# A change to a kernel

A Trainium2 kernel in raw Bass. Each change is traced through the code before it is run; then its result is given, and at the end why.

## The inputs

The reference program's inputs, by name, type and shape:

~~~text
x: float32 [8, 512, 256]
cond_256: float32 [8, 64]
cond_64: float32 [8, 64]
L0_cond_input_basis: float32 [64, 256]
L0_cond_mode_to_rank: float32 [64, 64]
L0_cond_output_basis: float32 [64, 256]
L0_ffn_router_w: float32 [256, 8]
L0_ffn_w1: float32 [8, 256, 512]
L0_ffn_w2: float32 [8, 512, 256]
L1_cond_q_right: float32 [4, 64]
L1_cond_spectral_gate: float32 [1, 1, 1, 64]
L1_ffn_wqkv: float32 [2, 256, 1536]
L1_ffn_q_scale: float32 [2, 64]
L1_ffn_k_scale: float32 [2, 64]
L1_ffn_wo: float32 [2, 512, 256]
L1_ffn_ln_g: float32 [2, 256]
L1_ffn_ln_b: float32 [2, 256]
L1_ffn_w1: float32 [2, 256, 1364]
L1_ffn_b1: float32 [2, 1364]
L1_ffn_w2: float32 [2, 682, 256]
L1_ffn_b2: float32 [2, 256]
~~~

## The kernel

This version passes the check below. Parts that the changes do not touch are left out, as marked.

~~~python
from contextlib import ExitStack
import concourse.bass as bass
from concourse import mybir
from concourse.alu_op_type import AluOpType as ALU
import numpy as np
F32 = mybir.dt.float32
BF16 = mybir.dt.bfloat16
U32 = mybir.dt.uint32
ACT = mybir.ActivationFunctionType
AX = mybir.AxisListType
P = 128
B, T, D = 8, 512, 256
DC = D // P
NW = T // P
K = 64
E, F = 8, 512
FC = F // P
TOP = 2
G = TOP * NW
TILES = TOP * B * T // P + E
PAIRS = TILES // 2
CH = B * NW
MW = K + E
N_MADE = 19
L = 2
H, DH = 8, 64
INNER = H * DH
IC = INNER // P
HID = D * 4 * 2 // 3
HJ = [P] * ((HID - P // 2) // P) + [(HID - P // 2) % P, P // 2]
NJ = len(HJ)
AT = [sum(HJ[:j]) for j in range(NJ)]
FULL = NJ - 2
GATE_AT = [HID + HJ[-1] + AT[j] for j in range(NJ - 1)] + [HID]
MASKED = -1.0e30
LN_EPS = 1e-5
NORM_FLOOR = 1e-24
LN_SHIFT = 2.0 ** 20
class Counter:
    def __init__(self, start=None):
        self.n = dict(start or {})
    def take(self, name, k):
        v = self.n.get(name, 0)
        self.n[name] = v + k
        return v
def window_start(s, l, w):
    return [dict(kind=kind, s=s, l=l, w=w) for kind in ("qkv", "rope", "square_sum", "norm", "turn")]
ORDERS = [line.split() for line in """
# ... lines 49 to 52 left out
""".strip().split("\n")]
def attention_steps(s, l, after, before=None):
    out = []
    for w in range(NW):
        following = window_start(s, l, w + 1) if w + 1 < NW else window_start(*after, 0) if after else []
        following = {x["kind"]: x for x in following}
        for name in ORDERS[w]:
# ... lines 60 to 65 left out
            if name.endswith("'"):
                at_ = (s, l, w - 1) if w else before and (*before, NW - 1)
            if at_:
                out.append(dict(kind=kind, s=at_[0], l=at_[1], w=at_[2], **(dict(g=int(g)) if g else {})))
    if after is None:
        for name in ORDERS[0]:
            if name.endswith("'"):
# ... lines 73 to 75 left out
def ffn_steps(s, l):
    def st(kind, **kw):
        return dict(kind=kind, s=s, l=l, **kw)
    out = [st("wo", c=c) for c in range(DC)] + [st("mean"), st("var"), st("hnorm")]
    out += [st("gate", j=j) for j in range(NJ)] + [st("gelu")]
    out += [st("value", j=j) for j in range(NJ - 1)] + [st("down", c=c) for c in range(DC)]
    return out
def load_steps(s):
    return [dict(kind="load", s=s), dict(kind="rotate", s=s)]
def pick_steps(s):
    return [dict(kind="pick", s=s, k=k) for k in range(TOP)]
def out_steps(s):
    return [dict(kind="out", s=s)]
FFN_AT = [4, 8, 12, 17, 17, 20, 20, 23, 26, 26, 28, 28, 33, 33, 33, 33, 35, 41, 49]
TAIL_AT = [18, 47, 60]
LOAD_AT = [8, 17, 26, 40]
VECTOR_LATER = dict(down=-2, fin=-3, hnorm=-2, mean=-2, out=-3, rr=1, score=-1, square_sum=-1, turn_p=-1, value=-1, var=-3, wo=-1)
SCALAR_LATER = dict(gate=1, gelu=6, load=1, mean=2, qkv=3, score=4, turn=1, var=3)
def own_order(steps, later):
    at = sorted(range(len(steps)), key=lambda n: (n + later.get(steps[n]["kind"], 0), n))
    return [steps[n] for n in at]
def place(attention, other, where):
    out, j = [], 0
    upto = before_next(attention)
    for i, x in enumerate(attention):
        while j < len(other) and min(where[j], upto) <= i:
            out.append(other[j])
            j += 1
        out.append(x)
    return out + other[j:]
def before_next(attention):
    found = [i for i, x in enumerate(attention) if x["kind"] == "qkv" and x["w"] == 0]
    return found[-1] if found else len(attention)
def head_of(g, hh):
    return 4 * (g // 2) + g % 2 + 2 * hh
USES = dict(qkv=3, turn=2, turn_r=1, wo=1, mean=1, var=1, gate=1, value=1, down=1, load=DC, rotate=DC, out=NW)
# ... lines 112 to 141 left out
    def section(att, after, before, other, where):
        return place(attention_steps(*att, after, before), other, where)
# ... lines 144 to 148 left out
    def front(picks):
        return (section((1, 0), (0, 1), (0, 0), ffn_steps(0, 0), ffn_at)
                + section((0, 1), (1, 1), (1, 0), picks + ffn_steps(1, 0), [0] * len(picks) + ffn_at))
# ... lines 152 to 161 left out
def build(nc, x, cond_256, cond_64, L0_cond_input_basis, L0_cond_mode_to_rank, L0_cond_output_basis,
# ... lines 163 to 166 left out
    NP = 3
    USE, WIN, GRP, FFN, OUTS = per["use"], per["win_qkv"], per["grp_pv"], per["ffn"], per["outs"]
    LOADS = per["load"]
    assert per["pick"] == LOADS
    assert USE % NP == 0 and WIN % 4 == 0 and GRP % 4 == 0
    ITER = B // 2
    hid_d = nc.dram_tensor("hid_rows", [P * CH, K], F32, kind="Internal").ap()
    w1p_d = nc.dram_tensor("w1_folded", [E * K, F], F32, kind="Internal").ap()
    slots_y = nc.dram_tensor("slots_y", [TILES * P, D], F32, kind="Internal").ap()
    SY = slots_y.rearrange("(u a p) d -> u p a d", p=P, a=2)
    x1 = nc.dram_tensor("x_after_moe", [B, P, NW, D], F32, kind="Internal").ap()
    with ExitStack() as whole:
        def scope(stack):
            return (lambda name, shape, dt=F32: stack.enter_context(nc.sbuf_tensor(name, shape, dt)),
                    lambda name, shape, dt=F32: stack.enter_context(nc.psum_tensor(name, shape, dt)),
                    lambda name: stack.enter_context(nc.semaphore(name)))
        sb, _, sem = scope(whole)
        ident = sb("ident", [P, P])
        mean_w = sb("mean_w", [P, P])
        ident_bf = sb("ident_bf", [P, P], BF16)
# ... lines 187 to 205 left out
        loaded = sem("loaded")
        small_b = sem("small_b")
        XROW = x.rearrange("b (w p) d -> b p w d", p=P)
        experts = ExitStack()
        sb_e = lambda name, shape, dt=F32: experts.enter_context(nc.sbuf_tensor(name, shape, dt))
        w1m = sb_e("w1m", [P, E, DC, F])
        w2m = sb_e("w2m", [P, E, FC, D])
        tile_w1 = sb_e("tile_w1", [1, TILES], U32)
        idx = sb_e("idx", [P, TILES], U32)
        tile_expert = sb_e("tile_expert", [1, TILES], U32)
        with ExitStack() as st:
            sb, ps, sem = scope(st)
            rw = sb("rw", [P, DC, E])
            basis = sb("basis", [K, D])
            basisT = sb("basisT", [P, DC, K])
            raw = sb("raw", [K, K])
            rawT = sb("rawT", [K, K])
            outb = sb("outb", [K, D])
            outbT = sb("outbT", [P, DC, K])
            c256 = sb("c256", [P, B])
            c64 = sb("c64", [K, B])
            aug = sb("aug", [K, 2 * K])
            row = sb("row", [K, 2 * K])
            below = sb("below", [K, K])
            small = sb("small", [K, 16])
            UT = sb("UT", [K, K])
            mtrT = sb("mtrT", [K, K])
            prod = sb("prod", [K, K])
            srow = sb("srow", [K, 1])
            cs = sb("cs", [K, B])
            base = sb("base", [K, MW])
            qr = sb("qr", [P, 4])
            nql = sb("nql", [P, 4])
            nqr = sb("nqr", [P, 4])
            ql = sb("ql", [P, 4])
            gate = sb("gate", [P, 1])
            ss = sb("ss", [P, 8])
            sq8 = sb("sq8", [P, 2, B])
            Lm = sb("Lm", [P, 4, 4])
            Rm = sb("Rm", [P, 4, 4])
            coef = sb("coef", [P, 4, 4])
            cterm = sb("cterm", [P, 4, 4])
            rtab = sb("rtab", [P, 4, NW, DH])
            sc = sb("sc", [P, L, 4, DH])
# ... lines 250 to 262 left out
            earlier = sb("earlier", [P, P], BF16)
# ... lines 264 to 267 left out
            sizes = [2 * B // 2 * MW, B // 2 * MW], [CH * E, CH * E] + [CH] * 6 + [B * G] * 3 + [TILES]
            starts = [[sum(of[:k]) for k in range(len(of))] for of in sizes]
            parts = [[late[i][:, a:a + n_] for a, n_ in zip(starts[i], sizes[i])] for i in range(2)]
            Z = parts[0][0][0:K, :].rearrange("p (a j n) -> p a j n", a=2, n=MW)
            M = parts[0][1].rearrange("p (j n) -> p j n", n=MW)
# ... lines 273 to 300 left out
            pb = ps("pb", [P, 512])
            rk = ps("rk", [P, 512])
            lnb_b = xb[:, 0, :]
            turn_bank = [tb, [xb[:, 2, :], xb[:, 3, :]]]
            proj_bank = [pb, xb[:, 1, :]]
            tok_bank = [xb[:, b, :] for b in range(4)] + [tb[0], tb[1], pb, rk]
            basis_in = sem("basis_in")
            small_in = sem("small_in")
            small_late = sem("small_late")
            made = sem("made")
            pe_prep = sem("pe_prep")
            v_prep = sem("v_prep")
            p_prep = sem("p_prep")
            a_prep = sem("a_prep")
            x_in = [sem(f"x_in{i}") for i in range(3)]
            x_full = sem("x_full")
            x_copied = sem("x_copied")
            proj_full = sem("proj_full_r")
            projT_done = sem("projT_done")
            w1p_full = sem("w1p_full")
            w1p_copied = sem("w1p_copied")
            w1p_stored = [sem(f"w1p_stored{i}") for i in range(4)]
            lnb_full = sem("lnb_full")
            UT_full = sem("UT_full")
            UT_copied = sem("UT_copied")
            mtr_full = sem("mtr_full")
            mtr_copied = sem("mtr_copied")
            z_ready = sem("z_ready")
            m_full = sem("m_full")
            m_ready = sem("m_ready")
            tok_full = sem("tok_full")
            lg_taken = sem("lg_taken")
            hid_taken = sem("hid_taken")
            hid_stored = sem("hid_stored")
            hits_ready = sem("hits_ready")
            gap_done = sem("gap_done")
            exp_done = sem("exp_done_a")
            totals_full = sem("totals_full")
            totals_ready = sem("totals_ready")
            count_full = sem("count_full")
            spread_ready = sem("spread_ready")
            rank_full = sem("rank_full")
            hot_ready = sem("hot_ready")
            hot_used = sem("hot_used")
            chunk_copied = sem("chunk_copied")
            N_SMALL = 8
            N_LATE = 16
            PREP_QN = 5
            N_POOL = 28
            ROUND = 1.5 * 2.0 ** 23
            with nc.Block() as block:
                @block.sync
                def _(sp):
                    n = [0, 0]
                    def small_load(dst, src, what=small_in):
                        sp.dma_start(dst, src, allow_slow_non_contiguous=True).then_inc(what, 16)
                        n[what is small_late] += 1
                    def load_x(b):
                        sp.dma_start(xin[b % 3][:, :, :], XROW[b]).then_inc(x_in[b % 3], 16)
                    sp.dma_start(raw[:, :], L0_cond_mode_to_rank).then_inc(basis_in, 16)
                    sp.dma_start(basis[:, :], L0_cond_input_basis).then_inc(basis_in, 16)
                    sp.dma_start(outb[:, :], L0_cond_output_basis).then_inc(basis_in, 16)
                    for b in range(3):
                        load_x(b)
                    for half in range(2):
                        small_load(c256[half * K:(half + 1) * K, :], cond_256.rearrange("b k -> k b"))
                        small_load(qr[half * K:(half + 1) * K, :], L1_cond_q_right.rearrange("q k -> k q"))
                        small_load(gate[half * K:(half + 1) * K, :],
                                   L1_cond_spectral_gate.rearrange("a b c k -> k (a b c)"))
                    small_load(c64[:, :], cond_64.rearrange("b k -> k b"))
                    small_load(rw[:, :, :], L0_ffn_router_w.rearrange("(c p) e -> p c e", p=P))
                    def load_w1(e):
                        sp.dma_start(w1m[:, e, :, :], L0_ffn_w1[e].rearrange("(c p) f -> p c f", p=P)
                                     ).then_inc(expert_w1, 16)
# ... lines 375 to 391 left out
                    small_load(b2[:, :, :], L1_ffn_b2.rearrange("l (c p) -> p l c", p=P), small_late)
                    assert n == [N_SMALL, N_LATE], n
                    for e in range(E):
                        sp.dma_start(w2m[:, e, :, :], L0_ffn_w2[e].rearrange("(c p) d -> p c d", p=P)
                                     ).then_inc(expert_w2, 16)
                    for l in range(L):
                        src = L1_ffn_w1[l].rearrange("(c p) n -> p c n", p=P)
                        for to, at_, n_ in ((0, 0, HID), (HID, HID + AT[-1], HJ[-1]), (HID + HJ[-1], HID, AT[-1])):
                            sp.dma_start(w1[:, l, :, to:to + n_], src[:, :, at_:at_ + n_]).then_inc(layer_weights, 16)
                    for l in range(L):
                        sp.dma_start(wqkv[:, l, :, :], L1_ffn_wqkv[l].rearrange("(c p) n -> p c n", p=P)
# ... lines 403 to 417 left out
                def _(pool):
                    pool.memset(ident[:, :], 0.0).then_inc(made, 1)
                    pool.memset(ones[:, :], 1.0).then_inc(made, 1)
                    pool.memset(below[:, :], 0.0).then_inc(made, 1)
                    pool.memset(mask[:, :, :], 0.0).then_inc(made, 1)
                    pool.memset(earlier[:, :], 1.0).then_inc(made, 1)
# ... lines 424 to 446 left out
                    def pool_step(ins):
                        n[0] += 1
                        ins.then_inc(p_prep, 1)
                        pool.wait_ge(p_prep, n[0])
# ... lines 451 to 463 left out
                    QN = n[0]
# ... lines 465 to 473 left out
                    W_, X_, Y_, Z_ = 0, 1, 2, 3
# ... lines 475 to 509 left out
                    pool_step(pool.tensor_copy(offset[:, :], off_i[:, :]))
                    assert n[0] == N_POOL, n[0]
                    pool.wait_ge(small_late, 16 * N_LATE)
                    for l in range(L):
                        for kind in range(4):
                            last = pool.tensor_tensor(tabs[:, l, kind, :, :], rtab[:, kind, :, :],
                                                   sc[:, l, kind, :].unsqueeze(1).to_broadcast([P, NW, DH]), ALU.mult)
                @block.tensor
                def _(pe):
# ... lines 519 to 521 left out
                    def done(mm):
                        n[0] += 1
                        mm.then_inc(pe_prep, 1)
                    done(pe.matmul(rk[0:K, 0:K], raw[:, :], raw[:, :], start=True, stop=True))
                    done(pe.transpose(pb[0:K, 0:K], raw[:, :], ident[0:K, 0:K]))
                    for c in range(DC):
                        pe.transpose(tb[0][:, c * K:(c + 1) * K], outb[:, c * P:(c + 1) * P], ident[0:K, 0:K])
                    for c in range(DC):
                        mm = pe.transpose(tb[1][:, c * K:(c + 1) * K], basis[:, c * P:(c + 1) * P], ident[0:K, 0:K])
                    done(mm)
                    assert n[0] == 3
                    def turn_x(b, c):
                        pe.wait_ge(x_in[b % 3], 16 * (b // 3) + 16)
                        if b >= 2:
                            pe.wait_ge(x_copied, DC * (b - 2) + c + 1)
                        for w in range(NW):
                            mm = pe.transpose(turn_bank[b % 2][c][:, w * P:(w + 1) * P],
                                              xin[b % 3][:, w, c * P:(c + 1) * P], ident[:, :])
                        mm.then_inc(x_full, 1)
                    def proj(b, c):
                        if c == 0:
                            pe.wait_ge(x_copied, DC * b + DC)
                            if b >= 2:
                                pe.wait_ge(projT_done, b - 1)
                        half = slice(b % 2 * K, b % 2 * K + K)
                        mm = pe.matmul(proj_bank[b % 2][half, :], basisT[:, c, :], xT[b % 2][:, c, :],
                                       start=(c == 0), stop=(c == DC - 1))
                        if c == DC - 1:
                            mm.then_inc(proj_full, 1)
                    def fold(e, c):
                        if c == 0:
                            pe.wait_ge(expert_w1, 16 * E)
                            pe.wait_ge(projT_done, B)
                            if e >= 2:
                                pe.wait_ge(w1p_copied, e - 1)
                        mm = pe.matmul(proj_bank[e % 2][0:K, :], outbT[:, c, :], w1m[:, e, c, :],
                                       start=(c == 0), stop=(c == DC - 1))
                        if c == DC - 1:
                            mm.then_inc(w1p_full, 1)
                    def router_product():
                        for c in range(DC):
                            mm = pe.matmul(lnb_b[0:K, K:K + E], outbT[:, c, :], rw[:, c, :],
                                           start=(c == 0), stop=(c == DC - 1))
                        mm.then_inc(lnb_full, 1)
                    beside = [(turn_x, 0, 0), (turn_x, 0, 1)]
                    for b in range(B):
                        if b + 1 < B:
                            beside += [(turn_x, b + 1, 0), (turn_x, b + 1, 1)]
                        beside += [(proj, b, 0), (proj, b, 1)]
                    beside += [(fold, e, c) for e in range(E) for c in range(DC)]
                    for k in range(K):
                        pe.wait_ge(v_prep, 3 + 3 * k)
                        pe.matmul(rk[0:K, k:K + k + 1], ident[0:K, k:k + 1].to_broadcast([K, K]), aug[:, k:K + k + 1],
                                  start=True, stop=True).then_inc(pe_prep, 1)
                        if k >= 4 and beside:
                            do, which, c = beside.pop(0)
                            do(which, c)
                    assert not beside
                    pe.wait_ge(small_in, 16 * N_SMALL)
                    router_product()
                    base_v = 3 + 3 * K
                    pe.wait_ge(v_prep, base_v)
                    pe.transpose(rk[0:K, 0:K], aug[:, K:2 * K], ident[0:K, 0:K]).then_inc(UT_full, 1)
                    pe.wait_ge(UT_copied, 1)
                    pe.wait_ge(w1p_copied, E)
                    pe.matmul(pb[0:K, 0:K], UT[:, :], rawT[:, :], start=True, stop=True).then_inc(mtr_full, 1)
                    pe.wait_ge(z_ready, 1)
                    for par in range(2):
                        mm = pe.matmul(xb[par * K:(par + 1) * K, 0, 0:B // 2 * MW], mtrT[:, :],
                                       Z[:, par, :, :].rearrange("p j n -> p (j n)"), start=True, stop=True)
                    mm.then_inc(m_full, 1)
                    pe.wait_ge(m_ready, 1)
                    for j in range(B // 2):
                        for w in range(NW):
                            for par in range(2):
                                half = slice(par * K, par * K + K)
                                mm = pe.matmul(tok_bank[2 * j + par][:, w * MW:(w + 1) * MW],
                                               projT[half, j, w * P:(w + 1) * P], M[half, j, :], start=True, stop=True)
                                if w == NW - 1:
                                    mm.then_inc(tok_full, 1)
                    all_hits = hits[:, :, :, :, :].rearrange("p b k w e -> p (b k w) e")
                    pe.wait_ge(hits_ready, 1)
                    pe.wait_ge(hid_taken, 3)
                    for e in range(E):
                        mm = pe.matmul(xb[0:K, 1, e:e + 1], all_hits[:, :, e], ones_bf[:, 0:1], start=True, stop=True)
                    mm.then_inc(totals_full, 1)
                    ranks = xb[:, 0, :]
                    pe.matmul(ranks, earlier[:, :], all_hits.rearrange("p g e -> p (g e)"), start=True, stop=False)
                    pe.wait_ge(totals_ready, 1)
                    pe.matmul(xb[:, 1, 2 * E:3 * E], ones_bf[0:K, :], totals[:, :], start=True, stop=True
                              ).then_inc(count_full, 1)
                    pe.wait_ge(spread_ready, 1)
                    pe.matmul(ranks, ones_bf[0:K, :], spread[:, :, :].rearrange("p g e -> p (g e)"),
                              start=False, stop=True).then_inc(rank_full, 1)
                    for b in range(B):
                        pe.wait_ge(hot_ready, b + 1)
                        for g in range(G):
                            mm = pe.matmul(xb[:, 2, 0:2 * TILES], hot_row[b % 2][:, :, g],
                                           hot_id[b % 2][:, :, :, g].rearrange("p a t -> p (a t)"),
                                           start=(b == 0 and g == 0), stop=(b == B - 1 and g == G - 1))
                        mm.then_inc(hot_used, 1)
                @block.vector
                def _(v):
                    n = [0]
                    def step(ins):
                        n[0] += 1
                        ins.then_inc(v_prep, 1)
                        v.wait_ge(v_prep, n[0])
                    v.wait_ge(made, N_MADE)
                    v.wait_ge(pe_prep, 3)
                    v.tensor_copy(rawT[:, :], pb[0:K, 0:K])
                    v.tensor_copy(basisT[:, :, :], tb[1][:, 0:DC * K].rearrange("p (c k) -> p c k", c=DC))
                    v.tensor_copy(outbT[:, :, :], tb[0][:, 0:DC * K].rearrange("p (c k) -> p c k", c=DC))
                    v.tensor_copy(aug[:, K:2 * K], ident[0:K, 0:K])
                    step(v.tensor_scalar(prod[:, :], ident[0:K, 0:K], 1e-4, None, ALU.mult))
                    step(v.tensor_tensor(aug[:, 0:K], rk[0:K, 0:K], prod[:, :], ALU.add))
                    v.tensor_copy(base[:, 0:K], ident[0:K, 0:K])
                    step(v.memset(small[:, :], 0.0))
                    for k in range(K):
                        step(v.tensor_scalar(small[:, 1:2], aug[:, k:k + 1], below[:, k:k + 1], None, ALU.mult))
                        live = slice(k, K + k + 1)
                        v.wait_ge(pe_prep, 3 + k + 1)
                        v.reciprocal(small[:, 0:1], rk[0:K, k:k + 1])
                        step(v.tensor_scalar(row[:, live], rk[0:K, live], small[:, 1:2], None, ALU.mult))
                        step(v.scalar_tensor_tensor(aug[:, live], row[:, live], small[:, 0:1], aug[:, live],
                                                    ALU.mult, ALU.add))
                    step(v.tensor_tensor(row[:, 0:K], aug[:, 0:K], ident[0:K, 0:K], ALU.mult))
                    step(v.tensor_reduce(small[:, 2:3], row[:, 0:K], AX.X, ALU.add))
                    v.wait_ge(UT_full, 1)
                    v.tensor_copy(UT[:, :], rk[0:K, 0:K]).then_inc(UT_copied, 1)
                    v.wait_ge(lnb_full, 1)
                    v.tensor_copy(base[:, K:MW], lnb_b[0:K, K:K + E])
                    v.wait_ge(a_prep, 4)
                    step(v.tensor_scalar(small[:, 5:6], small[:, 4:5], small[:, 4:5], small[:, 2:3],
                                         ALU.mult, ALU.mult))
                    step(v.tensor_scalar(small[:, 6:7], small[:, 5:6], -0.5, 1.5, ALU.mult, ALU.add))
                    v.wait_ge(mtr_full, 1)
                    step(v.tensor_tensor(prod[:, :], pb[0:K, 0:K], rawT[:, :], ALU.mult))
                    v.tensor_copy(mtrT[:, :], pb[0:K, 0:K])
                    step(v.tensor_reduce(small[:, 9:10], prod[:, :], AX.X, ALU.add))
                    step(v.tensor_scalar(small[:, 7:8], small[:, 9:10], 0.0, 2.0, ALU.is_ge, ALU.mult))
                    step(v.tensor_scalar(small[:, 8:9], small[:, 7:8], -1.0, small[:, 6:7], ALU.add, ALU.mult))
                    step(v.tensor_scalar(srow[:, :], small[:, 8:9], small[:, 4:5], None, ALU.mult))
                    step(v.tensor_scalar(cs[:, :], c64[:, :], srow[:, 0:1], None, ALU.mult))
                    for par in range(2):
                        last = v.tensor_tensor(Z[:, par, :, :],
                                               base[:, :].unsqueeze(1).to_broadcast([K, B // 2, MW]),
                                               cs[:, par:B:2].unsqueeze(2).to_broadcast([K, B // 2, MW]), ALU.mult)
                    last.then_inc(z_ready, 1)
                    v.wait_ge(m_full, 1)
                    for par in range(2):
                        half = slice(par * K, par * K + K)
                        last = v.tensor_tensor(M[half, :, :],
                                               xb[half, 0, 0:B // 2 * MW].rearrange("p (j n) -> p j n", j=B // 2),
                                               c256[half, par:B:2].unsqueeze(2).to_broadcast([K, B // 2, MW]), ALU.mult)
                    last.then_inc(m_ready, 1)
                    for b in range(B):
# ... lines 679 to 685 left out
                    def best(of, k, biggest):
                        step(v.tensor_reduce(biggest[:, :], of[:, :, :], AX.X, ALU.max))
                        step(v.tensor_tensor(top[:, :, :], of[:, :, :], biggest[:, :].unsqueeze(2).to_broadcast(by_chunk),
                                             ALU.is_equal))
                        step(v.tensor_tensor(top[:, :, :], top[:, :, :], rev[:, :].unsqueeze(1).to_broadcast(by_chunk),
                                             ALU.mult))
                        step(v.tensor_reduce(first_of[:, :], top[:, :, :], AX.X, ALU.max))
                        return v.tensor_tensor(
                            hits[:, :, k, :, :], top[:, :, :].rearrange("p (b w) e -> p b w e", b=B),
                            first_of[:, :].rearrange("p (b w) -> p b w", b=B).unsqueeze(3).to_broadcast([P, B, NW, E]),
                            ALU.is_equal)
                    step(best(lg, 0, m1))
# ... lines 698 to 700 left out
                    best(lg, 1, m2).then_inc(hits_ready, 1)
                    v.tensor_tensor(gap[:, :], m2[:, :], m1[:, :], ALU.subtract).then_inc(gap_done, 1)
                    v.wait_ge(totals_full, 1)
                    v.tensor_copy(totals[:, :], xb[0:K, 1, 0:E]).then_inc(totals_ready, 1)
                    v.wait_ge(totals_ready, 1)
                    v.tensor_tensor(spread[:, :, :], earlier[0:K, 0:K].unsqueeze(2).to_broadcast([K, K, E]),
                                    totals[:, :].unsqueeze(1).to_broadcast([K, K, E]), ALU.mult).then_inc(spread_ready, 1)
                    v.wait_ge(count_full, 1)
                    step(v.tensor_copy(count[:, :], xb[:, 1, 2 * E:3 * E]))
                    step(v.tensor_tensor(over[:, :, :], count[:, :].unsqueeze(2).to_broadcast([P, E, CH]),
                                         limit[:, :].unsqueeze(1).to_broadcast([P, E, CH]), ALU.is_gt))
                    step(v.tensor_reduce(tiles[:, :], over[:, :, :], AX.X, ALU.add))
                    step(v.tensor_tensor(behind[:, :, :], below_e[:, :, :],
                                         tiles[:, :].unsqueeze(1).to_broadcast([P, E, E]), ALU.mult))
# ... lines 715 to 729 left out
                    for b in range(B):
# ... lines 731 to 736 left out
                        step(v.tensor_tensor(hot_tile[:, :, :], iota_r[:, 0:TILES, :],
                                             tile_bf[:, b, :].unsqueeze(1).to_broadcast([P, TILES, 8]), ALU.is_equal))
                        v.tensor_scalar(hot_id[b % 2][:, 0, :, :], hot_tile[:, :, :], part[:, 0:1], None, ALU.mult)
                        v.tensor_tensor(
                            hot_id[b % 2][:, 1, :, :], hot_tile[:, :, :],
                            chunk[:, b, :, :].rearrange("p k w -> p (k w)").unsqueeze(1).to_broadcast([P, TILES, 8]),
                            ALU.mult).then_inc(hot_ready, 1)
                    tt_ = [1, TILES, E]
                    step(v.tensor_tensor(tile_a[:, :, :], offset[0:1, :].unsqueeze(2).to_broadcast(tt_),
                                         begin[0:1, :].unsqueeze(1).to_broadcast(tt_), ALU.is_ge))
                    step(v.tensor_reduce(tile_f[:, :], tile_a[:, :, :], AX.X, ALU.add))
                    v.tensor_scalar(tile_expert[:, :], tile_f[:, :], -1.0, None, ALU.add)
                    v.tensor_scalar(tile_w1[:, :], tile_f[:, :], -1.0, float(K), ALU.add, ALU.mult)
                    v.wait_ge(chunk_copied, 1)
# ... lines 751 to 753 left out
                    step(v.tensor_scalar(den[:, :], eg[:, :], 1.0, 2.0, ALU.add, ALU.mult))
                    step(v.reciprocal(den[:, :], den[:, :]))
                    wk = wts[:, :, :].rearrange("p b (k w) -> p b k w", k=TOP)
                    dn = den[:, :].rearrange("p (b w) -> p b w", b=B)
# ... lines 758 to 760 left out
                def _(a):
                    for l in range(L):
                        for side in range(2):
                            f = side * HID
                            a.dma_start(b1raw[:, l, side, 0:FULL],
                                        L1_ffn_b1[l, f:f + FULL * P].rearrange("(j p) -> p j", p=P),
                                        allow_slow_non_contiguous=True).then_inc(small_b, 16)
                            for j in range(FULL, NJ):
                                a.dma_start(b1raw[0:HJ[j], l, side, j:j + 1],
                                            L1_ffn_b1[l, f + AT[j]:f + AT[j] + HJ[j]].rearrange("(p o) -> p o", o=1),
                                            allow_slow_non_contiguous=True).then_inc(small_b, 16)
                    a.preload_act_table_set("natural_log_exp_and_others")
                    def copy_x(b, c):
                        a.wait_ge(x_full, b * DC + c + 1)
                        if b >= 2:
                            a.wait_ge(proj_full, b - 1)
                        a.copy(xT[b % 2][:, c, :], turn_bank[b % 2][c][:, :]).then_inc(x_copied, 1)
                    def copy_proj(b):
                        half = slice(b % 2 * K, b % 2 * K + K)
                        a.wait_ge(proj_full, b + 1)
                        a.copy(projT[half, b // 2, :], proj_bank[b % 2][half, :]).then_inc(projT_done, 1)
                    for c in range(DC):
                        copy_x(0, c)
                    for b in range(B):
                        if b + 1 < B:
                            for c in range(DC):
                                copy_x(b + 1, c)
                        copy_proj(b)
                        if b == 2:
                            a.wait_ge(p_prep, PREP_QN)
                            a.activation(ss[:, 2:4], ss[:, 0:2], ACT.Ln).then_inc(a_prep, 1)
                            a.wait_ge(a_prep, 1)
                            a.activation(ss[:, 2:4], ss[:, 2:4], ACT.Exp, scale=-0.5).then_inc(a_prep, 1)
                    for e in range(E):
                        a.wait_ge(w1p_full, e + 1)
                        if e >= 4:
                            a.wait_ge(w1p_stored[e % 4], 16 * (e // 4))
                        a.copy(w1p[e % 4], proj_bank[e % 2][0:K, :]).then_inc(w1p_copied, 1)
                        a.wait_ge(w1p_copied, e + 1)
                        a.dma_start(w1p_d[e * K:(e + 1) * K, :], w1p[e % 4]).then_inc(w1p_stored[e % 4], 16)
                    base_v = 3 + 3 * K
                    a.wait_ge(v_prep, base_v + 2)
                    a.activation(small[:, 3:4], small[:, 2:3], ACT.Ln).then_inc(a_prep, 1)
                    a.wait_ge(a_prep, 3)
                    a.activation(small[:, 4:5], small[:, 3:4], ACT.Exp, scale=-0.5).then_inc(a_prep, 1)
                    for b in range(B):
                        a.wait_ge(lg_taken, b + 1)
                        a.copy(hidtok[:, b * NW:(b + 1) * NW, :],
                               tok_bank[b][:, 0:NW * MW].rearrange("p (w n) -> p w n", w=NW)[:, :, 0:K]
                               ).then_inc(hid_taken, 1)
                    a.wait_ge(gap_done, 1)
                    a.activation(eg[:, :], gap[:, :], ACT.Exp).then_inc(exp_done, 1)
                    a.wait_ge(hot_used, B)
                    a.copy(chunk_sum[:, :], xb[:, 2, TILES:2 * TILES]).then_inc(chunk_copied, 1)
        with ExitStack() as st:
            sb, ps, sem = scope(st)
            NB = 6
            hx = [sb(f"hx{i}", [P, 2, K]) for i in range(NB)]
            w1x = [sb(f"w1x{i}", [P, F]) for i in range(NB)]
            xs = [sb(f"xs{i}", [P, P]) for i in range(2)]
            tanh = [sb(f"tanh{i}", [P, FC, P]) for i in range(2)]
            hT = [sb(f"hT{i}", [P, 2, FC, P]) for i in range(2)]
            yt = [sb(f"yt{i}", [P, 2, D]) for i in range(NB)]
# ... lines 824 to 837 left out
            def wait_done(eng, s, value):
                if not (isinstance(value, int) and value <= 0):
                    eng.wait_ge(s, value)
            def pairs_walk(eng, one):
                with eng.Fori(0, PAIRS // NB - 1) as i:
                    for k in range(NB):
                        one(i * NB + k, k, i, PAIRS)
                for k in range(NB):
                    one(PAIRS - NB + k, k, PAIRS // NB - 1, NB - k)
            with nc.Block() as block:
                @block.sync
                def _(sp):
                    def fetch(u, k):
                        for par in range(2):
                            row_ = sp.value_load(tile_w1[0:1, bass.ds(u * 2 + par, 1)], min_val=0, max_val=(E - 1) * K)
                            sp.dma_start(w1x[k][par * K:(par + 1) * K, :], w1p_d[bass.ds(row_, K), :]).then_inc(w1_in[k], 16)
# ... lines 854 to 856 left out
                    def one(u, k, i, left):
                        sp.wait_ge(y_copied, u * 2 + 3)
                        sp.dma_start(SY[u], yt[k][:, :, :]).then_inc(y_stored[k], 16)
                        if left > NB:
                            fetch(u + NB, k)
# ... lines 862 to 865 left out
                def _(pool):
                    for u in range(PAIRS):
                        if u >= NB:
                            pool.wait_ge(x_full, u - NB + 1)
                        for par in range(2):
                            t = 2 * u + par
                            pool.indirect_dma_start(
                                out=hx[u % NB][:, par, :], out_offset=None, in_=hid_d,
                                in_offset=bass.IndirectOffsetOnAxis(ap=idx[:, t:t + 1], axis=0)
                            ).then_inc(pair_in[u % NB], 16)
                @block.tensor
                def _(pe):
                    def turn_x(u, k, n):
                        pe.wait_ge(pair_in[k], n * 32 + 32)
                        wait_done(pe, xs_done, u)
                        pe.transpose(xb[:, :], hx[k][:, :, :].rearrange("p a r -> p (a r)"), ident[:, :]).then_inc(x_full, 1)
                    def up(u, k, n):
                        pe.wait_ge(w1_in[k % NB], n * 32 + 32)
                        pe.wait_ge(xs_done, u + 1)
                        for j in range(FC):
                            for par in range(2):
                                half = slice(par * K, par * K + K)
                                mm = pe.matmul(ub[k % 2][par][:, j, :], w1x[k % NB][half, j * P:(j + 1) * P],
                                               xs[k % 2][half, :], start=True, stop=True)
                        mm.then_inc(u_full, 1)
                    def down(u, k):
                        for par in range(2):
                            e = pe.value_load(tile_expert[0:1, bass.ds(u * 2 + par, 1)], min_val=0, max_val=E - 1)
                            pe.wait_ge(h_done, u * 2 + (par + 1))
                            if par == 0:
                                pe.wait_ge(y_copied, u * 2 + 1)
                            for j in range(FC):
                                mm = pe.matmul(yb[par][:, 0:D], hT[k % 2][:, par, j, :],
                                               w2m[:, bass.ds(e, 1), j, :].rearrange("p o d -> p (o d)"),
                                               start=(j == 0), stop=(j == FC - 1))
                            mm.then_inc(y_full, 1)
                    def one(u, k, i, left):
                        if left > 2:
                            turn_x(u + 2, (k + 2) % NB, i + (k + 2) // NB)
                        if left > 1:
                            up(u + 1, k + 1, i + (k + 1) // NB)
                        down(u, k)
# ... lines 908 to 917 left out
                    def silu(u, k):
                        for par in range(2):
                            v.wait_ge(tanh_done, u * 2 + (par + 1))
                            v.scalar_tensor_tensor(hT[k % 2][:, par, :, :], tanh[par][:, :, :], 1.0, ub[k % 2][par][:, :, :],
                                                   ALU.add, ALU.mult).then_inc(h_done, 1)
                    def one(u, k, i, left):
                        if left > 1:
                            silu(u + 1, k + 1)
                        v.wait_ge(y_full, u * 2 + 2)
                        v.wait_ge(y_stored[k], i * 16 + 16)
                        v.tensor_copy(yt[k][:, 1, :], yb[1][:, 0:D]).then_inc(y_copied, 1)
# ... lines 929 to 933 left out
                    def copy_x(u, k):
                        a.wait_ge(x_full, u + 1)
                        a.copy(xs[k % 2][:, :], xb[:, :]).then_inc(xs_done, 1)
                    def act(u, k):
                        a.wait_ge(u_full, u + 1)
                        for par in range(2):
                            wait_done(a, h_done, u * 2 + (par - 1))
                            a.activation(tanh[par][:, :, :], ub[k % 2][par][:, :, :], ACT.Tanh, scale=0.5
                                         ).then_inc(tanh_done, 1)
                    def one(u, k, i, left):
                        if left > 2:
                            copy_x(u + 2, k + 2)
                        if left > 1:
                            act(u + 1, k + 1)
                        a.wait_ge(y_full, u * 2 + 1)
                        a.wait_ge(y_stored[k], i * 16 + 16)
                        a.copy(yt[k][:, 0, :], yb[0][:, 0:D]).then_inc(y_copied, 1)
# ... lines 951 to 955 left out
        with ExitStack() as st:
# ... lines 957 to 1032 left out
            def at(count, i, per_body, mul=1, add=0):
                return i * (per_body * mul) + (count * mul + add)
            def wait(eng, s, value):
                if not (isinstance(value, int) and value <= 0):
                    eng.wait_ge(s, value)
            def wait_taken(eng, u, i):
                eng.wait_ge(proj_taken[u % NP], at(u // NP, i, USE // NP, 1, 1))
            def wait_full(eng, u, i):
                eng.wait_ge(proj_full, at(u, i, USE, 1, 1))
                return pj[u % NP]
            def xs(s, c, t0=0, n=T):
                return xT[s][:, c, 1 - c + t0:1 - c + t0 + n]
            def walk(eng, one, later):
                for st in own_order(first, later):
                    one(st, 0)
                with eng.Fori(0, ITER - 1) as i:
                    for st in own_order(body, later):
                        one(st, i)
                for st in own_order(last, later):
                    one(st, ITER - 1)
            def move_p(eng, copy, st, i):
                g = st["grp"]
                n = 2 if st["w"] else 1
                eng.wait_ge(pt_full, at(g, i, GRP, 1, 1))
                wait(eng, pv_done, at(g, i, GRP, 1, -3))
                copy(pT[:, g % 4, :, 0:n, :], pt[g % 2][:, :, 0:n, :]).then_inc(pt_taken[g % 2], 1)
            with nc.Block() as block:
                @block.sync
                def _(sp):
                    def fetch(n):
                        sp.dma_start(x1tok[:, :, :], XROW[n]).then_inc(loaded, 16)
                    def fetch_again(n):
                        sp.dma_start(x1out[:, :, :], x1[n]).then_inc(reloaded, 16)
# ... lines 1066 to 1094 left out
                def _(pe):
# ... lines 1096 to 1105 left out
                    def bank(u, i):
                        wait(pe, proj_taken[u % NP], at(u // NP, i, USE // NP))
                        return pj[u % NP]
                    def one(st, i):
# ... lines 1110 to 1203 left out
                        elif kind == "mean":
                            pe.wait_ge(xsum_ready, at(st["ffn"], i, FFN, 1, 1))
                            o = bank(u, i)
                            pe.matmul(o[:, :], mean_w[:, :], xsq[:, 0, :], start=True, stop=True).then_inc(proj_full, 1)
                        elif kind == "var":
                            pe.wait_ge(var_in, at(st["ffn"], i, FFN, 1, 1))
                            o = bank(u, i)
                            pe.matmul(o[:, :], mean_w[:, :], xsq[:, 0, :], start=True, stop=True).then_inc(proj_full, 1)
                        elif kind in ("gate", "value"):
                            j = st["j"]
# ... lines 1214 to 1353 left out
                def _(v):
# ... lines 1355 to 1362 left out
                    def one(st, i):
# ... lines 1364 to 1392 left out
                        elif kind == "square_sum":
# ... lines 1394 to 1399 left out
                            v.wait_ge(summed, at(win, i, WIN, 1, 1))
                            v.tensor_scalar(ss[:, :], ss[:, :], NORM_FLOOR, None, ALU.max).then_inc(floored, 1)
                        elif kind == "norm":
                            win = st["win"]
                            v.wait_ge(added, at(win, i, WIN, 1, 1))
                            v.wait_ge(norm_ready, at(win, i, WIN, 1, 1))
                            v.tensor_tensor(
                                roped[:, :, :].rearrange("p k (h d) -> p (k h) d", h=H),
                                direct[:, :, :].rearrange("p k (h d) -> p (k h) d", h=H),
                                rn[:, :].unsqueeze(2).to_broadcast([P, 2 * H, DH]), ALU.mult).then_inc(rope_done, 1)
                        elif kind == "score":
                            n = 2 * P if w else P
# ... lines 1412 to 1424 left out
                        elif kind == "rr":
                            win = st["win"]
                            wait(v, o_ready, at(win, i, WIN))
                            v.wait_ge(exp_done, at(win, i, WIN, 4, 4))
                            v.reciprocal(rr[:, :], rs[:, win % 2, :]).then_inc(inverted, 1)
                            v.wait_ge(inverted, at(win, i, WIN, 2, 1))
                            v.tensor_copy(rr_wide[:, :, :], rr[:, :].unsqueeze(2).to_broadcast([P, H, DH])
# ... lines 1432 to 1495 left out
_INS = ["x", "cond_256", "cond_64", "L0_cond_input_basis", "L0_cond_mode_to_rank", "L0_cond_output_basis",
# ... lines 1497 to 1499 left out
def kernel(**inputs):
# ... lines 1501 to 1506 left out
    for name in _INS + ["rotary"]:
        a = rotary_tables() if name == "rotary" else _np.ascontiguousarray(inputs[name])
        arrays[f"in_{name}_dram"] = a
        args.append(nc.dram_tensor(f"in_{name}_dram", a.shape, _mybir.dt.from_np(a.dtype), kind="ExternalInput").ap())
    args.append(nc.dram_tensor("out_0_dram", (B, T, D), F32, kind="ExternalOutput").ap())
# ... lines 1512 to 1515 left out
~~~

## The check

Each version is built for the chip and then run in the instruction-level simulator with its race detector on. The run must end, and the outputs must be finite and agree with the reference within bounds. A version can fail by a data race, a semaphore race, a deadlock, NaN or inf, wrong values, a read of memory that it has not written, or a refusal by the build. The simulator fills memory that was never written with NaN and refuses most reads of bytes that still belong to an earlier tile. The race detector takes semaphore waits and drains, with what follows from them, as order. Queue order serves between TensorE's matmuls and transposes, except in the row-tile case below; on another engine it does not order a compute instruction's write after an earlier compute instruction's read, whatever the distance. It also counts as data races, when nothing orders them, two engines on one PSUM bank and 32-partition quadrant, reads included; two matmuls from different row tiles of one tiling mode into one bank and quadrant; and two Pool instructions in which different Q7 cores both read or both write the same 16 partitions, the cores being counted from each operand's start partition. A wait on an engine's compute instruction covers its earlier compute instructions. Most reads of SBUF or PSUM bytes last written under another tensor's name are refused, padding included.

## Change 1, to the kernel above

~~~diff
--- before.py
+++ after.py
@@ -13,6 +13,7 @@
 DC = D // P
 NW = T // P
 K = 64
+Q = 32
 E, F = 8, 512
 FC = F // P
 TOP = 2
@@ -224,8 +225,16 @@
             outbT = sb("outbT", [P, DC, K])
             c256 = sb("c256", [P, B])
             c64 = sb("c64", [K, B])
-            aug = sb("aug", [K, 2 * K])
-            row = sb("row", [K, 2 * K])
+            aug = sb("aug", [K, K])
+            elim = sb("elim", [K, 2, Q])
+            diag = sb("diag", [K, Q])
+            across = [sb(f"across{i}", [K, Q]) for i in range(2)]
+            factor = [sb(f"factor{i}", [K, 2]) for i in range(2)]
+            EQ = sb("EQ", [Q, Q])
+            GQ = sb("GQ", [Q, Q])
+            HQ = sb("HQ", [Q, Q])
+            EHQ = sb("EHQ", [K, Q])
+            row = sb("row", [K, Q])
             below = sb("below", [K, K])
             small = sb("small", [K, 16])
             UT = sb("UT", [K, K])
@@ -321,7 +330,7 @@
             w1p_copied = sem("w1p_copied")
             w1p_stored = [sem(f"w1p_stored{i}") for i in range(4)]
             lnb_full = sem("lnb_full")
-            UT_full = sem("UT_full")
+            quad_full = sem("quad_full")
             UT_copied = sem("UT_copied")
             mtr_full = sem("mtr_full")
             mtr_copied = sem("mtr_copied")
@@ -346,6 +355,10 @@
             N_SMALL = 8
             N_LATE = 16
             PREP_QN = 5
+            PER = 5 * Q - 2
+            AT_1 = 5 + PER
+            AT_2 = AT_1 + 5
+            AT_3 = AT_2 + 3 + PER
             N_POOL = 28
             ROUND = 1.5 * 2.0 ** 23
             with nc.Block() as block:
@@ -569,19 +582,26 @@
                             beside += [(turn_x, b + 1, 0), (turn_x, b + 1, 1)]
                         beside += [(proj, b, 0), (proj, b, 1)]
                     beside += [(fold, e, c) for e in range(E) for c in range(DC)]
-                    for k in range(K):
-                        pe.wait_ge(v_prep, 3 + 3 * k)
-                        pe.matmul(rk[0:K, k:K + k + 1], ident[0:K, k:k + 1].to_broadcast([K, K]), aug[:, k:K + k + 1],
-                                  start=True, stop=True).then_inc(pe_prep, 1)
-                        if k >= 4 and beside:
+                    def run_beside(n_):
+                        for _ in range(n_):
                             do, which, c = beside.pop(0)
                             do(which, c)
-                    assert not beside
+                    lo, hi = slice(0, Q), slice(Q, K)
+                    pe.wait_ge(v_prep, 3)
+                    run_beside(20)
+                    pe.wait_ge(v_prep, AT_1)
+                    pe.matmul(rk[lo, K:K + Q], elim[lo, 1, :], aug[lo, hi], start=True, stop=True).then_inc(quad_full, 1)
+                    run_beside(1)
+                    pe.wait_ge(v_prep, AT_2)
+                    pe.matmul(rk[hi, K + Q:K + 2 * Q], GQ[:, :], HQ[:, :], start=True, stop=True).then_inc(quad_full, 1)
+                    pe.matmul(lnb_b[hi, 0:Q], HQ[:, :], EQ[:, :], start=True, stop=True).then_inc(quad_full, 1)
+                    run_beside(len(beside))
                     pe.wait_ge(small_in, 16 * N_SMALL)
+                    pe.wait_ge(v_prep, AT_2 + 2)
                     router_product()
-                    base_v = 3 + 3 * K
-                    pe.wait_ge(v_prep, base_v)
-                    pe.transpose(rk[0:K, 0:K], aug[:, K:2 * K], ident[0:K, 0:K]).then_inc(UT_full, 1)
+                    pe.wait_ge(v_prep, AT_3)
+                    pe.matmul(rk[lo, K + 3 * Q:K + 4 * Q], EHQ[hi, :], elim[hi, 1, :], start=True, stop=True
+                              ).then_inc(quad_full, 1)
                     pe.wait_ge(UT_copied, 1)
                     pe.wait_ge(w1p_copied, E)
                     pe.matmul(pb[0:K, 0:K], UT[:, :], rawT[:, :], start=True, stop=True).then_inc(mtr_full, 1)
@@ -632,23 +652,55 @@
                     v.tensor_copy(rawT[:, :], pb[0:K, 0:K])
                     v.tensor_copy(basisT[:, :, :], tb[1][:, 0:DC * K].rearrange("p (c k) -> p c k", c=DC))
                     v.tensor_copy(outbT[:, :, :], tb[0][:, 0:DC * K].rearrange("p (c k) -> p c k", c=DC))
-                    v.tensor_copy(aug[:, K:2 * K], ident[0:K, 0:K])
+                    v.tensor_copy(elim[0:Q, 1, :], ident[0:Q, 0:Q])
+                    v.tensor_copy(elim[Q:K, 1, :], ident[Q:K, Q:K])
+                    v.tensor_copy(diag[0:Q, :], ident[0:Q, 0:Q])
+                    v.tensor_copy(diag[Q:K, :], ident[Q:K, Q:K])
                     step(v.tensor_scalar(prod[:, :], ident[0:K, 0:K], 1e-4, None, ALU.mult))
-                    step(v.tensor_tensor(aug[:, 0:K], rk[0:K, 0:K], prod[:, :], ALU.add))
+                    step(v.tensor_tensor(elim[0:Q, 0, :], rk[0:Q, 0:Q], prod[0:Q, 0:Q], ALU.add))
+                    step(v.tensor_tensor(aug[:, :], rk[0:K, 0:K], prod[:, :], ALU.add))
                     v.tensor_copy(base[:, 0:K], ident[0:K, 0:K])
                     step(v.memset(small[:, :], 0.0))
-                    for k in range(K):
-                        step(v.tensor_scalar(small[:, 1:2], aug[:, k:k + 1], below[:, k:k + 1], None, ALU.mult))
-                        live = slice(k, K + k + 1)
-                        v.wait_ge(pe_prep, 3 + k + 1)
-                        v.reciprocal(small[:, 0:1], rk[0:K, k:k + 1])
-                        step(v.tensor_scalar(row[:, live], rk[0:K, live], small[:, 1:2], None, ALU.mult))
-                        step(v.scalar_tensor_tensor(aug[:, live], row[:, live], small[:, 0:1], aug[:, live],
-                                                    ALU.mult, ALU.add))
-                    step(v.tensor_tensor(row[:, 0:K], aug[:, 0:K], ident[0:K, 0:K], ALU.mult))
-                    step(v.tensor_reduce(small[:, 2:3], row[:, 0:K], AX.X, ALU.add))
-                    v.wait_ge(UT_full, 1)
-                    v.tensor_copy(UT[:, :], rk[0:K, 0:K]).then_inc(UT_copied, 1)
+                    step(v.memset(UT[:, :], 0.0))
+                    def eliminate(r):
+                        for k in range(Q):
+                            to = across[k % 2]
+                            by = factor[k % 2]
+                            step(v.transpose(to[r, :], elim[r, 0, k:k + 1].to_broadcast([Q, Q])))
+                            step(v.reciprocal(small[r, 0:1], to[r, k:k + 1]))
+                            step(v.tensor_scalar(by[r, :], elim[r, :, k], small[r, 0:1], -1.0, ALU.mult, ALU.mult))
+                            if k < Q - 1:
+                                v.scalar_tensor_tensor(elim[r, 0, k + 1:Q], to[r, k + 1:Q], by[r, 0:1], elim[r, 0, k + 1:Q],
+                                                       ALU.mult, ALU.add).then_inc(v_prep, 1)
+                                v.scalar_tensor_tensor(elim[r, 1, k + 1:Q], to[r, k + 1:Q], by[r, 1:2], elim[r, 1, k + 1:Q],
+                                                       ALU.mult, ALU.add).then_inc(v_prep, 1)
+                                v.wait_ge(v_prep, n[0] + 1)
+                                n[0] += 2
+                    lo, hi = slice(0, Q), slice(Q, K)
+                    eliminate(lo)
+                    assert n[0] == AT_1, n
+                    step(v.tensor_tensor(row[lo, :], elim[lo, 0, :], diag[lo, :], ALU.mult))
+                    step(v.tensor_reduce(small[lo, 2:3], row[lo, :], AX.X, ALU.add))
+                    v.reciprocal(small[lo, 1:2], small[lo, 2:3]).then_inc(v_prep, 1)
+                    v.transpose(EQ[:, :], elim[lo, 1, :]).then_inc(v_prep, 1)
+                    n[0] += 2
+                    v.tensor_copy(UT[lo, lo], elim[lo, 1, :])
+                    v.wait_ge(quad_full, 1)
+                    v.tensor_copy(GQ[:, :], rk[lo, K:K + Q])
+                    v.wait_ge(v_prep, n[0])
+                    step(v.tensor_scalar(HQ[:, :], rk[lo, K:K + Q], small[lo, 1:2], None, ALU.mult))
+                    assert n[0] == AT_2, n
+                    v.wait_ge(quad_full, 2)
+                    step(v.tensor_tensor(elim[hi, 0, :], aug[hi, hi], rk[hi, K + Q:K + 2 * Q], ALU.subtract))
+                    v.wait_ge(quad_full, 3)
+                    step(v.tensor_scalar(EHQ[hi, :], lnb_b[hi, 0:Q], -1.0, None, ALU.mult))
+                    eliminate(hi)
+                    step(v.tensor_copy(UT[hi, hi], elim[hi, 1, :]))
+                    assert n[0] == AT_3, n
+                    step(v.tensor_tensor(row[hi, :], elim[hi, 0, :], diag[hi, :], ALU.mult))
+                    step(v.tensor_reduce(small[hi, 2:3], row[hi, :], AX.X, ALU.add))
+                    v.wait_ge(quad_full, 4)
+                    v.tensor_copy(UT[lo, hi], rk[lo, K + 3 * Q:K + 4 * Q]).then_inc(UT_copied, 1)
                     v.wait_ge(lnb_full, 1)
                     v.tensor_copy(base[:, K:MW], lnb_b[0:K, K:K + E])
                     v.wait_ge(a_prep, 4)
@@ -798,8 +850,7 @@
                         a.copy(w1p[e % 4], proj_bank[e % 2][0:K, :]).then_inc(w1p_copied, 1)
                         a.wait_ge(w1p_copied, e + 1)
                         a.dma_start(w1p_d[e * K:(e + 1) * K, :], w1p[e % 4]).then_inc(w1p_stored[e % 4], 16)
-                    base_v = 3 + 3 * K
-                    a.wait_ge(v_prep, base_v + 2)
+                    a.wait_ge(v_prep, AT_3 + 2)
                     a.activation(small[:, 3:4], small[:, 2:3], ACT.Ln).then_inc(a_prep, 1)
                     a.wait_ge(a_prep, 3)
                     a.activation(small[:, 4:5], small[:, 3:4], ACT.Exp, scale=-0.5).then_inc(a_prep, 1)
~~~

### Trace

1. Hunks in order.
 - `Q = 32` is new.
 - SBUF: `aug` shrinks to [64,64] and `row` to [64,32]. New are `elim`, `diag`, `across`, `factor`, `EQ`, `GQ`, `HQ` and `EHQ`.
 - `UT_full` becomes `quad_full`. Constants `PER`, `AT_1`, `AT_2` and `AT_3` are added.
 - TensorE: the 64 row-broadcast matmuls go. In come `run_beside`, four 32x32 matmuls into `rk` and `lnb_b`, and a new wait before `router_product`.
 - VectorE: setup copies, a UT memset, `eliminate` on two halves, and the block assembly of `UT`.
 - ScalarE: its wait becomes `AT_3 + 2`.

2. Counts on `v_prep`. Setup steps are prod 1, elim 2, aug 3, small 4, UT 5. `eliminate` gives 5 per trip for k=0..30 and 3 for k=31: 31*5+3 = 158 = `PER`. So AT_1 = 163. Then row 164, reduce 165, reciprocal 166, EQ transpose 167 and HQ 168 = AT_2. Subtract is 169, EHQ 170, the second half ends at 328, and the UT[hi,hi] copy is 329 = 168+3+158 = AT_3. The last row and reduce are 330 and 331, which is ScalarE's `AT_3 + 2`. Both asserts hold.

3. Does the relaxed wait inside `eliminate` leave a race? At k=0 with n=8 after the third step, two `scalar_tensor_tensor` instructions raise the count to 9 and 10, and `v.wait_ge(v_prep, n[0] + 1)` waits for 9. The next transpose reads `elim[r, 0, 1:2]`, written by the first of the two, and writes `across[1]`. The second still reads `across[0]` and `factor[0]` and writes plane 1. The transpose's own step waits for 11, covering the second before `by` reads `elim[r, 1, 1]`. `across[0]` is rewritten at k=2, after those waits. At a middle trip, k=15, the parity alternates the same way. At k=31 no pair is issued and every step waits. VectorE's queue is strict FIFO by the Trainium skill's PSUM page, and only VectorE increments `v_prep` in the printed lines, so 9 can only mean that the first finished.

4. Are the values right without the `below` mask? The broadcast transpose puts column k on every partition; by symmetry it is row k. For row k itself the factor is about -1, so its later columns become near zero. Rows i<k then carry only rounding residue, and `to[k+1:Q]` takes entries only from rows beyond k, so the residue never reaches a used value. Column i of row i stays untouched from step i on, so the masked sum with `diag` yields the pivots. Plane 1 is multiplied on the right by (I - e_k l_k^T) in rising k, giving L^-T, which is what the old transpose into `UT` produced.

5. Block algebra. Matmul 1 is E^T A12 = G, with E = L11^-T. HQ = D^-1 G = L21^T. Matmul 2 is G^T H, and `aug[hi, hi]` minus it is the Schur complement. Matmul 3 is H^T E^T = (EH)^T, negated into `EHQ`. Matmul 4 is EHQ^T W22 = -E H W22, the upper right block of L^-T. UT[hi,lo] stays zero from the memset. The algebra agrees with the old result.

6. First reads of new bytes. `elim` plane 1 and `diag` are copied for both halves; plane 0 lo is written at 2, hi at 169. `GQ` has no increment of its own, but HQ's step at 168 follows it on VectorE, and TensorE waits for AT_2, which also covers `EQ` at 167. HQ's scalar `small[lo, 1:2]` is preceded by a wait for 167. `EHQ[hi, :]` is complete at 170 and TensorE reads it after 329. `UT[lo, lo]` and `UT[hi, hi]` precede `UT_copied`. No unwritten read remains.

7. PSUM. Matmul 1 writes `rk` quadrant 0 after 163; VectorE last read `rk` at count 3 and next reads after `quad_full` 1. Matmul 2 writes `rk` quadrant 1 after HQ's read has finished. Matmul 3 writes `xb` bank 0, quadrant 1, while VectorE may read `rk`: another bank. `router_product` writes bank 0 on quadrants 0 and 1, and could meet VectorE's read of `lnb_b[hi, 0:Q]`; `pe.wait_ge(v_prep, AT_2 + 2)` is 170, the EHQ read itself, which closes that. Matmul 4 uses row tile 32 into `rk` quadrant 0, where matmul 1 used row tile 0; the chain `quad_full` 1, VectorE, AT_3 orders them. Each has `start=True`, and no accumulation is open in either bank at the time.

8. Side work issued earlier. `run_beside(20)` starts after count 3, where the old loop started later. `proj` writes `pb` and `turn_x` writes `tb`, which VectorE copied out before step 1, so count 3 covers those reads and `basisT`. `beside` holds 2+14+16+16 = 48 = 20+1+27; `assert not beside` is gone, yet the last call drains the list. None of these entries uses `rk` or `xb` bank 0.

9. Could the queues lock? VectorE's first elimination no longer waits on TensorE. The side work needs ScalarE's copies; ScalarE's wait on v_prep 331 comes after all its w1p copies. TensorE reaches matmuls 2 and 3 before the remaining folds, and VectorE continues to 329 without anything later from TensorE. Matmul 4 then releases `quad_full` 4, `UT_copied` and the rest. Pool's lines between are partly left out; nothing printed ties them to the removed increments. The old `pe_prep` increments went together with their waits.

10. Operand legality. Every partition range starts at 0 or 32. The matmuls pair lhsT and rhs on the same partitions (0 to 31, then 32 to 63), with outputs at 0 or 32. Transposes are 32x32, which the VectorE page gives as its block size; on a stride-0 input or an fp32 one the Trainium skill does not say. Each VectorE instruction has at most one PSUM tensor, and two-SBUF operands share a quadrant. The SBUF growth is roughly half a KiB.

11. Rounding. The elimination remains unpivoted fp32 with the same 1e-4 shift, in blocked order. Dead-row residue is scaled by later pivots but feeds no output, so finite growth there is harmless.

12. Weighing: no fault was found on any schedule. The riskiest new access is `router_product` into the bank holding matmul 3's result, closed by `pe.wait_ge(v_prep, AT_2 + 2)`; next is the wait on `n[0] + 1`, closed by FIFO order and the transpose's own step. The remaining doubt is the builder's view of the broadcast transpose. The forecast is a pass.

Verdict before the run: it passes the check (chance of passing: 85 in 100).

### Result

The version passed the check. It also gave the right result on a Trainium2 chip.

## Why change 1 passed

A near version failed with a data race:

~~~text
PsumBankConflict: PSUM bank conflict (core 0): DVE READ(rk) and the earlier PE WRITE(rk) both use PSUM bank 7, partitions 32-63, and nothing orders them: the earlier instruction is PE instruction #66 and engine DVE is only synchronized with PE instructions through #65.
Prior Instruction I-390 :  PE Matmult out=[dt.float32@rk_set+16512:[[512, 32], [1, 32]]] in=[dt.float32@EQ_set:[[32, 32], [1, 32]], dt.float32@HQ_set:[[32, 32], [1, 32]]] start_tensor_calc=True stop_tensor_calc=True tile_size=(32, 32) tile_position=(0, 32)  update:S[quad_full]++1
[cut]
~~~

From that version to this one:

~~~diff
--- before.py
+++ after.py
@@ -595,7 +595,8 @@
                     pe.wait_ge(v_prep, AT_2)
                     pe.matmul(rk[hi, K + Q:K + 2 * Q], GQ[:, :], HQ[:, :], start=True, stop=True).then_inc(quad_full, 1)
-                    pe.matmul(rk[hi, K + 2 * Q:K + 3 * Q], HQ[:, :], EQ[:, :], start=True, stop=True).then_inc(quad_full, 1)
+                    pe.matmul(lnb_b[hi, 0:Q], HQ[:, :], EQ[:, :], start=True, stop=True).then_inc(quad_full, 1)
                     run_beside(len(beside))
                     pe.wait_ge(small_in, 16 * N_SMALL)
+                    pe.wait_ge(v_prep, AT_2 + 2)
                     router_product()
                     pe.wait_ge(v_prep, AT_3)
@@ -693,5 +694,5 @@
                     step(v.tensor_tensor(elim[hi, 0, :], aug[hi, hi], rk[hi, K + Q:K + 2 * Q], ALU.subtract))
                     v.wait_ge(quad_full, 3)
-                    step(v.tensor_scalar(EHQ[hi, :], rk[hi, K + 2 * Q:K + 3 * Q], -1.0, None, ALU.mult))
+                    step(v.tensor_scalar(EHQ[hi, :], lnb_b[hi, 0:Q], -1.0, None, ALU.mult))
                     eliminate(hi)
                     step(v.tensor_copy(UT[hi, hi], elim[hi, 1, :]))
~~~

The easiest place to break was the pair of matmuls behind `pe.wait_ge(v_prep, AT_2)`. VectorE starts the subtract that reads `rk[hi, K + Q:K + 2 * Q]` at `v.wait_ge(quad_full, 2)`, which covers the first of them only. The second matmul may still be writing then.

In the near version it wrote `rk[hi, K + 2 * Q:K + 3 * Q]`: other columns, but the same bank and quadrant. The message says this. PE #66, with `EQ` and `HQ` as inputs, wrote bank 7, partitions 32-63, while DVE was synchronized only through #65. The DVE read is likely the subtract, since the printed part does not show its operands.

The rule is stated by the check and by the PSUM page: two engines must not touch one bank and 32-partition quadrant unordered, whatever the columns.

The passing version writes `lnb_b[hi, 0:Q]`, which is `xb[:, 0, :]`, another bank. VectorE reads it only after `v.wait_ge(quad_full, 3)`. The move creates a new neighbour: `router_product` writes `lnb_b[0:K, K:K + E]`, in the same bank and covering that quadrant. `pe.wait_ge(v_prep, AT_2 + 2)` waits for 170, the step that reads `lnb_b` into `EHQ`. The near version lacks that wait, but its third matmul writes `rk`, not `lnb_b`; no run is shown of a version with the move and without the wait.

The trace in hindsight. The forecast was right. Step 7 decided it: it puts matmul 3 in "another bank" than the `rk` read, and closes `router_product` with count 170. Step 2 has one slip: "Both asserts hold". The diff has three on these counts, `AT_1`, `AT_2` and `AT_3`; recounted they are 163, 168 and 329, and all hold. The other counts stand: 158 per half, 331 for ScalarE, 48 side entries. Step 10 left open whether a 32x32 transpose of a stride-0 fp32 input is accepted; the build and simulator pass settles that for the checker, and the separate chip run gave the right result. Step 9 left Pool's unprinted lines open; the run ended, so no lock arose from them there.

To carry over. When matmuls issued back to back write one PSUM bank and quadrant, check that a reader of the first result waits for the last of them, or that the later one writes another bank. If a result is moved to another bank, check what else writes that bank and which wait orders it after the read.
